# Entry threshold of the exact layer-1 softmax path, and the VectorE loops and store handshake inside that path

A Trainium2 kernel in raw Bass, reviewed for correctness before it was run.

## The reference

~~~python
import numpy as np
import jax
import jax.numpy as jnp
def _softmax(x, axis=-1):
    return jax.nn.softmax(x, axis=axis)
def _gelu(x):
    return jax.nn.gelu(x, approximate=True)
def _silu(x):
    return jax.nn.silu(x)
def _sigmoid(x):
    return jax.nn.sigmoid(x)
def _layernorm(x, axis=-1, eps=1e-05):
    m = jnp.mean(x, axis=axis, keepdims=True)
    v = jnp.var(x, axis=axis, keepdims=True)
    return (x - m) / jnp.sqrt(v + eps)
def _scatter_add(tgt, idx, src, axis=0):
    return tgt.at[idx].add(src)
def _segment_sum(src, seg, n):
    return jax.ops.segment_sum(src, seg, n)
kernel_name = 'mk_adj_resnorm_d2_adj_r2_3bf313'
def setup_inputs(seed: int=0):
    np.random.seed(seed)
    _w = jnp.asarray
    def _rec_inputs():
        import jax
        import jax.numpy as jnp
        _gk = jax.random.key(seed)
        x = -0.0005207 + 1.001 * jax.random.normal(jax.random.fold_in(_gk, 1), (4096, 128), jnp.float32)
        _w = (1.0 + jnp.arange(4096, dtype=jnp.float32)) ** (-0.5)
        _w = _w / _w.mean()
        _pij = jnp.clip(0.00390625 * _w[:, None] * _w[None, :], 0.0, 1.0)
        _a = jax.random.uniform(jax.random.fold_in(_gk, 2), (4096, 4096)) < _pij
        _af = _a.astype(jnp.float32)
        adj = _af
        return (x, adj)
    x, adj = _rec_inputs()
    def _L0_gnn_setup():
        import jax, jax.numpy as jnp
        import numpy as np
        N = 4096
        DIN = 128
        DOUT = 128
        EDGE_P = 0.004
        key = jax.random.key(seed)
        k1, k2, k3, k4, k5 = jax.random.split(key, 5)
        h = jax.random.normal(k1, (N, DIN), dtype=jnp.float32)
        adj = (jax.random.uniform(k2, (N, N)) < EDGE_P).astype(jnp.float32)
        xav_w = float(np.sqrt(6.0 / (DIN + DOUT)))
        weight = jax.random.uniform(k3, (DIN, DOUT), minval=-xav_w, maxval=xav_w, dtype=jnp.float32)
        xav_a = float(np.sqrt(6.0 / (DOUT + 1)))
        a_l = jax.random.uniform(k4, (DOUT,), minval=-xav_a, maxval=xav_a, dtype=jnp.float32)
        a_r = jax.random.uniform(k5, (DOUT,), minval=-xav_a, maxval=xav_a, dtype=jnp.float32)
        b = jnp.zeros((DOUT,), dtype=jnp.float32)
        return {'h': h, 'adj': adj, 'weight': weight, 'a_l': a_l, 'a_r': a_r, 'b': b}
    _L0_gnn_all = _L0_gnn_setup()
    _L0_gnn_in = {k: v for k, v in _L0_gnn_all.items() if k in ('weight', 'a_l', 'a_r', 'b')}
    del _L0_gnn_all
    def _L1_gnn_setup():
        import jax, jax.numpy as jnp
        import numpy as np
        N = 4096
        IN_F = 128
        OUT_F = 128
        ATTN_DIM = 2
        NEG_INF = -1e+18
        key = jax.random.key(seed)
        k1, k2, k3, k4, k5 = jax.random.split(key, 5)
        node_feats = jax.random.normal(k1, (N, IN_F), dtype=jnp.float32)
        Ahat = (jax.random.uniform(k2, (N, N)) < 0.01).astype(jnp.float32)
        Ahat = Ahat.at[jnp.arange(N), jnp.arange(N)].set(1.0)
        bound_w = 1.0 / np.sqrt(IN_F)
        bound_wa = 1.0 / np.sqrt(OUT_F)
        bound_a = 1.0 / np.sqrt(2 * ATTN_DIM)
        w = jax.random.uniform(k3, (IN_F, OUT_F), minval=-bound_w, maxval=bound_w, dtype=jnp.float32)
        w_a = jax.random.uniform(k4, (OUT_F, ATTN_DIM), minval=-bound_wa, maxval=bound_wa, dtype=jnp.float32)
        a = jax.random.uniform(k5, (2 * ATTN_DIM, 1), minval=-bound_a, maxval=bound_a, dtype=jnp.float32)
        return {'node_feats': node_feats, 'Ahat': Ahat, 'w': w, 'w_a': w_a, 'a': a}
    _L1_gnn_all = _L1_gnn_setup()
    _L1_gnn_in = {k: v for k, v in _L1_gnn_all.items() if k in ('w', 'w_a', 'a')}
    del _L1_gnn_all
    return {'x': x, 'adj': adj, 'L0_gnn_weight': _L0_gnn_in['weight'], 'L0_gnn_a_l': _L0_gnn_in['a_l'], 'L0_gnn_a_r': _L0_gnn_in['a_r'], 'L0_gnn_b': _L0_gnn_in['b'], 'L1_gnn_w': _L1_gnn_in['w'], 'L1_gnn_w_a': _L1_gnn_in['w_a'], 'L1_gnn_a': _L1_gnn_in['a']}
def reference(x, adj, L0_gnn_weight, L0_gnn_a_l, L0_gnn_a_r, L0_gnn_b, L1_gnn_w, L1_gnn_w_a, L1_gnn_a):
    import jax
    import jax.numpy as jnp
    def _L0_gnn_ref(h, adj, weight, a_l, a_r, b):
        import jax, jax.numpy as jnp
        import numpy as np
        N = 4096
        DIN = 128
        DOUT = 128
        EDGE_P = 0.004
        x = h @ weight
        el = x @ a_l
        er = x @ a_r
        mask = adj != 0
        scores = el[:, None] + er[None, :]
        attn = jnp.exp(jax.nn.leaky_relu(scores, negative_slope=0.2))
        attn = jnp.where(mask, attn, 0.0)
        denom = jnp.maximum(attn.sum(axis=-1, keepdims=True), 1e-12)
        A = attn / denom
        out = A @ x + b
        return out
    def _L1_gnn_ref(node_feats, Ahat, w, w_a, a):
        import jax, jax.numpy as jnp
        import numpy as np
        N = 4096
        IN_F = 128
        OUT_F = 128
        ATTN_DIM = 2
        NEG_INF = -1e+18
        h_prime = node_feats @ w
        h_reduced = h_prime @ w_a
        f_src = (h_reduced @ a[:ATTN_DIM]).squeeze(-1)
        f_dst = (h_reduced @ a[ATTN_DIM:]).squeeze(-1)
        e = f_src[:, None] + f_dst[None, :]
        masked_e = jnp.where(Ahat > 0, e, NEG_INF)
        attn_scores = jax.nn.softmax(masked_e, axis=-1)
        out = attn_scores @ h_prime
        return jax.nn.relu(out)
    x = _layernorm(x + _L0_gnn_ref(x, adj, L0_gnn_weight, L0_gnn_a_l, L0_gnn_a_r, L0_gnn_b), axis=-1)
    x = _layernorm(x + _L1_gnn_ref(x, adj, L1_gnn_w, L1_gnn_w_a, L1_gnn_a), axis=-1)
    return x
_drawn_inputs = setup_inputs
def setup_inputs(seed=0):
    import zlib
    import numpy as np
    out = dict(_drawn_inputs(seed))
    spreads = {'L0_gnn_b': (0.0, 0.1)}
    factors = {'L1_gnn_w_a': 4.115, 'L1_gnn_a': 8.0}
    for name, (base, spread) in spreads.items():
        noise = np.random.default_rng([zlib.crc32(name.encode()), seed]).standard_normal(out[name].shape)
        drawn = base * np.exp(spread * noise) if base else spread * noise
        out[name] = jnp.asarray(drawn.astype(out[name].dtype))
    for name, factor in factors.items():
        out[name] = (out[name] * factor).astype(out[name].dtype)
    return out
~~~

## The kernel before

This version passed the check below.

Parts that the change does not touch are left out, as marked.

~~~python
from contextlib import ExitStack
import numpy as np
import concourse.bass as bass
from concourse import mybir
ALU = mybir.AluOpType
ACT = mybir.ActivationFunctionType
F32 = mybir.dt.float32
F16 = mybir.dt.float16
BF16 = mybir.dt.bfloat16
I8 = mybir.dt.int8
I32 = mybir.dt.int32
AX = mybir.AxisListType
P = 128
N = 4096
D = 128
DA = D + 1
DV = D + 2
TILES = N // P
HALF = N // 2
HB = HALF // P
QB = HB // 2
RING = 4
AHEAD = 2
BANK = 512
PER_BANK = BANK // DA
BANKS = -(-HB // PER_BANK)
SLOTS = BANKS * PER_BANK
GROUP = 4
GROUPS = TILES // GROUP
FIN = 4
A_GROUPS = GROUPS // 2
RESIDENT = TILES // 2
SWEEPS0 = 2
L1 = 2
SLOPE = 0.2
EPS = 1e-5
TINY = 1e-12
LOG2E = 1.4426950408889634
LN2_HI = 355.0 / 512.0
LN2_LO = -2.12194440e-4
EXPONENT = 1 << 23
EXP_MASK = 0x7F800000
V_SCALE = 13
W_WIDTHS = [D + 2, D, D, D, D, P, 2, P, 1]
W_AT = [sum(W_WIDTHS[:k]) for k in range(len(W_WIDTHS) + 1)]
W_COLS = W_AT[-1]
NEG_INF = -1e18
TE_LOW, TE_HIGH = 47.0, 187.0
class Chain:
    def __init__(self, eng, sem, call, per):
        self.eng, self.sem, self.call, self.per, self.k = eng, sem, call, per, 0
    def inc(self, ins):
        self.k += 1
        ins.then_inc(self.sem, 1)
    def wait(self):
        self.eng.wait_ge(self.sem, self.call * self.per + self.k)
    def step(self, ins):
        self.inc(ins)
        self.wait()
    def end(self):
        assert self.k == self.per, (self.k, self.per)
class Tile:
    def __init__(self, w, base, i=0):
        self.w, self.base, self.i = w, base, i
        self.jt = base + i * RING
        self.n = w * TILES + self.jt
        self.slot = base % RING
        self.resident = base % 2 == 0
        self.half = base // 2 + i * (RING // 2)
        self.again_slot = base // 2 % 2
        self.n_after_ring = w > 0 or base >= RING
        self.first = isinstance(i, int) and base == 0
        self.last = isinstance(i, int) and base == TILES - 1
    def ahead(self, k):
        if self.base + k >= TILES and isinstance(self.i, int):
            return Tile(self.w + 1, self.base + k - TILES)
        return Tile(self.w, self.base + k, self.i)
def turns(eng, w, lo, n, tile, before=None):
    with eng.Fori(0, n) as i:
        if before:
            before(i)
        for u in range(RING):
            tile(Tile(w, lo + u, i))
def build(nc, adjT, adj, xT, x, weights_d, out):
    with ExitStack() as ctx:
        def sb(name, shape, dt=F32):
            return ctx.enter_context(nc.sbuf_tensor(name, shape, dt))
        def sem(name):
            return ctx.enter_context(nc.semaphore(name))
        signs = sb("signs", [P, RESIDENT, N], I8)
        adj_ring = sb("adj_ring", [P, RING, HALF])
        pair = sb("pair", [P, RING, HALF])
        pair16 = pair[:, :, :].bitcast(BF16)
        V = sb("V", [P, TILES * 2 * DV], F16)
        V_v = V[:, :].rearrange("p (t c) -> p t c", c=2 * DV)
        elb = [V[:, h * HB * 2 * DV:h * HB * 2 * DV + 2 * HALF].bitcast(F32) for h in range(2)]
        haug = sb("haug", [P, TILES, DA])
        obuf = haug[:, 0:HB, 0:D]
        fin = haug[:, HB:2 * HB, 0:D]
        xs = sb("xs", [P, TILES, D])
        read0 = sb("read0", [P, HB - BANKS // 2 * PER_BANK, D])
        xT_sb = signs[:, RESIDENT - 4:RESIDENT, :].rearrange("p t n -> p (t n)").bitcast(F32)
        weights = sb("weights", [P, W_COLS])
        w0, w0T, w1_sb, w1T_sb, bb, ident, alr, waT_f, adst_f = (
            weights[:, a:z] for a, z in zip(W_AT, W_AT[1:]))
        waT, adst = waT_f[0:2, :], adst_f[0:2, :]
        wad = sb("wad", [P, 1])
        wf = sb("wf", [P, 1])
        ones = sb("ones", [P, D])
        walb = sb("walb", [P, P])
        xmb = sb("xmb", [P, P])
        zeros = sb("zeros", [P, PER_BANK * DA], BF16)
        elr = sb("elr", [P, TILES, 2])
        Fj = sb("Fj", [P, TILES])
        fe = sb("fe", [P, 2, SLOTS])
        den = sb("den", [P, SLOTS])
        coef = sb("coef", [P, SLOTS])
        none = sb("none", [P, SLOTS])
        stats = sb("stats", [P, GROUP, 6])
        scratch = sb("scratch", [P, 2])
        mv = [sb(f"mv{k}", [P, GROUP, 2]) for k in range(2)]
        veps = [sb(f"veps{k}", [P, GROUP]) for k in range(2)]
        rstd = [sb(f"rstd{k}", [P, GROUP]) for k in range(2)]
        half_neg = sb("half_neg", [P, GROUP])
        x1n = sb("x1n", [P, GROUP, D])
        x1T = sb("x1T", [P, GROUP * P])
        xsum = sb("xsum", [P, GROUPS])
        xtot = sb("xtot", [P, 1])
        hmean = sb("hmean", [P, D])
        k_int = sb("k_int", [P, GROUP], I32)
        u1 = sb("u1", [P, GROUP])
        u2 = sb("u2", [P, GROUP])
        rj = sb("rj", [P, GROUP])
        hmax = sb("hmax", [P, GROUP])
        hmax1 = sb("hmax1", [P, GROUP])
        hexp = sb("hexp", [P, GROUP], I32)
        hinv = sb("hinv", [P, GROUP], I32)
        q = sb("q", [P, GROUP])
        kf = sb("kf", [P, TILES])
        hef = sb("hef", [P, TILES])
        te = sb("te", [P, TILES])
        tec = sb("tec", [P, TILES])
        pj = sb("pj", [P, TILES], I32)
        pj_f = pj[:, :].bitcast(F32)
        kpart = sb("kpart", [P, 1])
        k1 = sb("k1", [1, 1])
        Kb = sb("Kb", [P, 1])
        far = sb("far", [P, 2, TILES])
        far_any = sb("far_any", [P, 1])
        flag = sb("flag", [1, 1], I32)
        fb = V[:, 0:2 * N].bitcast(F32)
        hfull = haug[:, :, 0:D]
        adj_row = adj_ring[:, 0:2, :].rearrange("p a n -> p (a n)")
        e_row = pair[:, 0:2, :].rearrange("p a n -> p (a n)")
        t_row = pair[:, 2:4, :].rearrange("p a n -> p (a n)")
        wfb = sb("wfb", [P, P])
        g_max = sb("g_max", [P, 1])
        g_sum = sb("g_sum", [P, 1])
        g_rec = sb("g_rec", [P, 1])
        g_y = sb("g_y", [P, D])
        g_out = sb("g_out", [P, D])
        acc = ctx.enter_context(nc.psum_tensor("acc", [P, BANKS, BANK], F32))
        ps_t = ctx.enter_context(nc.psum_tensor("ps_t", [P, BANK], F32))
        ps_h = ctx.enter_context(nc.psum_tensor("ps_h", [P, BANK], F32))
        small = [ps_t, ps_h]
        def el_bank(c):
            return acc[:, c, :] if c < 4 else small[c % 2][:, :]
        def acc_of(block, bank0=0):
            c = block % PER_BANK * DA
            return acc[:, bank0 + block // PER_BANK, c:c + DA]
        def den_of(bank0, banks):
            return acc[:, bank0:bank0 + banks, 0:PER_BANK * DA].rearrange(
                "p k (s c) -> p k s c", c=DA)[:, :, :, D]
# ... lines 174 to 228 left out
        g_w = sem("g_w")
        g_x = sem("g_x")
        g_t = sem("g_t")
        g_tc = sem("g_tc")
        g_f = sem("g_f")
        g_fc = sem("g_fc")
        g_h = sem("g_h")
        g_hc = sem("g_hc")
        g_adj = sem("g_adj")
        g_own = sem("g_own")
# ... lines 239 to 245 left out
        g_row = sem("g_row")
        g_stored = sem("g_stored")
        BLOCKS = [HB, HB, HB, QB, QB]
        COL0 = [0, HALF, 0, HALF, HALF + QB * P]
        BANK0 = [0, 0, 0, 0, BANKS // 2]
        NBANKS = [-(-n // PER_BANK) for n in BLOCKS]
        BY_DVE = [BANKS // 2, BANKS // 2, BANKS // 2, 1, 1]
        SHARE = BY_DVE[0] * PER_BANK
        TURNS = TILES // RING
# ... lines 255 to 299 left out
        def _(sp):
# ... lines 301 to 303 left out
            def load(t):
                tiles_used(sp, t)
                sp.dma_start(adj_ring[:, t.slot, :],
                             adjT[t.w, bass.ds(t.jt, 1), :, :].rearrange("a p n -> p (a n)"))\
                  .then_inc(adj_in[t.slot], 16)
            for jt in range(RING):
                load(Tile(0, jt))
            sp.dma_start(xs[:, :, :], x.rearrange("(t p) d -> p t d", p=P)).then_inc(x_in, 16)
            turns(sp, 0, RING, TURNS - 1, load)
            turns(sp, 1, 0, TURNS, load)
            def load_again(t):
# ... lines 315 to 320 left out
                sp.dma_start(adj_ring[:, t.again_slot, 0:cols],
                             adjT[COL0[t.w] // HALF, bass.ds(t.jt, 1), :, off:off + cols]
                             .rearrange("a p n -> p (a n)")).then_inc(again_in[t.again_slot], 16)
            def odd(t):
# ... lines 325 to 342 left out
            far_nodes = sp.value_load(flag[0:1, 0:1], min_val=0, max_val=N)
            with sp.If(far_nodes > 0):
                with sp.Fori(0, TILES) as t:
                    sp.wait_ge(g_e, t * 3 + 2)
                    sp.dma_start(adj_row, adj.rearrange("(t p) n -> t p n", p=P)[bass.ds(t, 1), :, :]
                                 .rearrange("a p n -> p (a n)")).then_inc(g_adj, 16)
                    sp.wait_ge(g_row, t + 1)
                    sp.dma_start(out.rearrange("(t p) d -> t p d", p=P)[bass.ds(t, 1), :, :]
                                 .rearrange("a p d -> p (a d)"), g_out[:, :]).then_inc(g_stored, 16)
        @block.gpsimd
        def _(pool):
# ... lines 354 to 358 left out
            pool.wait_ge(w_in, 16)
            pool.tensor_tensor(xs[:, :, :], xs[:, :, :],
                               bb.unsqueeze(1).to_broadcast([P, TILES, D]), ALU.add).then_inc(xb_done, 1)
            pool.wait_ge(consts, 4)
            pool.wait_ge(xb_done, 1)
            def add_share(w):
                pool.wait_ge(freed_a, (w + 1) * (BANKS - BY_DVE[w]))
                ys = xs[:, w * HB + SHARE:(w + 1) * HB, :]
                pool.tensor_tensor(ys, ys, read0[:, 0:HB - SHARE, :], ALU.add).then_inc(y0_added, 1)
            def rsqrt(c, k=0):
                c.step(pool.tensor_tensor(rstd[k][:, :], veps[k][:, :], half_neg[:, :], ALU.pow))
            def keep(g):
                pool.wait_ge(norm_done, g + 1)
                pool.tensor_copy(xs[:, g * GROUP:(g + 1) * GROUP, :], x1n[:, :, :]).then_inc(x1_kept, 1)
            add_share(0)
            for g in range(GROUPS):
# ... lines 375 to 378 left out
                if g < A_GROUPS:
# ... lines 380 to 382 left out
                    for k in range(GROUP):
                        ins = pool.tensor_scalar(x1n[:, k, :], xs[:, g * GROUP + k, :], mv[0][:, k, 0:1],
                                                 rstd[0][:, k:k + 1], ALU.subtract, ALU.mult)
                    ins.then_inc(norm_done, 1)
# ... lines 387 to 402 left out
            far_nodes = pool.value_load(flag[0:1, 0:1], min_val=0, max_val=N)
            with pool.If(far_nodes > 0):
                with pool.Fori(0, TILES) as t:
                    pool.wait_ge(g_var, t + 1)
                    pool.tensor_tensor(rstd[0][:, :], veps[0][:, :], half_neg[:, :], ALU.pow).then_inc(g_pow, 1)
        @block.scalar
        def _(act):
# ... lines 410 to 419 left out
            def tile0(t):
                s = t.slot
                if t.resident:
                    adj_arrived(act, t)
                    act.activation(signs[:, bass.ds(t.half, 1), COL0[t.w]:COL0[t.w] + HALF]
                                   .rearrange("p a n -> p (a n)"), adj_ring[:, s, :], ACT.Sign)
                if scores_by_act(t):
                    if t.n_after_ring:
                        act.wait_ge(masked, t.n - RING + 1)
                    act.activation(pair[:, s, :], elb[t.w], ACT.Relu, bias=elr[:, bass.ds(t.jt, 1), 1])\
                       .then_inc(scored_a, 1)
                    act.wait_ge(scored_a, t.w * TURNS + t.base // RING + t.i + 1)
# ... lines 432 to 463 left out
            def scale(t):
# ... lines 465 to 467 left out
                act.activation(pair16[:, t.slot, 0:BLOCKS[t.w] * P],
                               signs[:, bass.ds(t.half, 1), cols_of(t.w)].rearrange("p a n -> p (a n)"),
                               ACT.Relu, scale=pj_f[:, bass.ds(t.jt, 1)]).then_inc(scaled_a, 1)
            for c in range(4):
                copy_el(c)
# ... lines 473 to 505 left out
            far_nodes = act.value_load(flag[0:1, 0:1], min_val=0, max_val=N)
            with act.If(far_nodes > 0):
                with act.Fori(0, GROUPS) as g:
                    act.wait_ge(g_t, g + 1)
                    act.activation(x1T[:, :], ps_t[:, :], ACT.Copy).then_inc(g_tc, 1)
                    act.wait_ge(g_f, g + 1)
                    act.activation(fb[:, bass.ds(g * BANK, BANK)], acc[:, 0, :], ACT.Copy).then_inc(g_fc, 1)
                    act.wait_ge(g_h, g + 1)
                    act.activation(hfull[:, bass.ds(g * GROUP, GROUP), :],
                                   acc[:, 1, :].rearrange("p (k d) -> p k d", d=D), ACT.Copy).then_inc(g_hc, 1)
                with act.Fori(0, TILES) as t:
                    act.wait_ge(g_e, t * 3 + 5)
                    act.activation(e_row, e_row, ACT.Exp, bias=g_max[:, 0:1], accum_out=g_sum[:, 0:1])\
# ... lines 519 to 524 left out
        def _(dve):
# ... lines 526 to 547 left out
            def score(t):
                if scores_by_act(t) or t.w == L1:
                    return
                if t.n_after_ring:
                    dve.wait_ge(masked, t.n - RING + 1)
                dve.tensor_scalar(pair[:, t.slot, :], elb[t.w], elr[:, bass.ds(t.jt, 1), 1], 0.0,
                                  ALU.add, ALU.max).then_inc(scored_v, 1)
            def mask(t):
# ... lines 556 to 564 left out
            def read_out0(w):
# ... lines 566 to 575 left out
                for n in range(SHARE):
                    y = xs[:, w * HB + n, :]
                    ins = dve.scalar_tensor_tensor(out=y, in0=acc_of(n)[:, 0:D], scalar=coef[:, n:n + 1],
                                                   in1=y, op0=ALU.mult, op1=ALU.add)
# ... lines 580 to 582 left out
            def moments(c, rows, k=0):
                dve.memset(scratch[:, 0:1], 0.0)
                for n in range(GROUP):
                    ins = dve.bn_stats(stats[:, n, :], rows(n))
                c.step(ins)
                dve.memset(scratch[:, 1:2], 0.0)
                for n in range(GROUP):
                    ins = dve.bn_aggr(mv[k][:, n, :], stats[:, n, :])
                c.step(ins)
            def variance(g):
# ... lines 593 to 597 left out
                if g % A_GROUPS == SHARE // GROUP:
                    dve.wait_ge(y0_added, g // A_GROUPS + 1)
                moments(c, lambda n: xs[:, g * GROUP + n, :])
                dve.tensor_scalar(veps[0][:, :], mv[0][:, :, 1], EPS, None, ALU.add).then_inc(var_done, 1)
                c.end()
            def norm(g):
# ... lines 604 to 606 left out
                for k in range(GROUP):
                    ins = dve.tensor_scalar(x1n[:, k, :], xs[:, g * GROUP + k, :], mv[0][:, k, 0:1],
                                            rstd[0][:, k:k + 1], ALU.subtract, ALU.mult)
                ins.then_inc(norm_done, 1)
# ... lines 611 to 666 left out
                    weigh_h(a)
                tile0(Tile(0, jt))
            dve.wait_ge(elr_copied, 11)
            turns(dve, 0, RING, TURNS - 2, tile0)
            for jt in range(TILES - RING, TILES):
                if jt == TILES - AHEAD:
                    dve.wait_ge(el_copied, N // BANK)
                tile0(Tile(0, jt))
            dve.wait_ge(fe_done, 2)
            dve.wait_ge(xb_done, 1)
            for jt in range(TILES):
                if jt == 1:
                    read_out0(0)
                for stage, g in plan0["dve"].get(jt, []):
                    stages[stage](g)
                if jt == 26:
                    dve.wait_ge(u_done, A_GROUPS)
                    dve.tensor_reduce(kpart[:, :], kf[:, 0:HB], AX.X, ALU.max).then_inc(k_part, 1)
                if jt == 30:
                    dve.wait_ge(k_row, 1)
                    dve.tensor_reduce(k1[:, :], ps_t[0:1, 0:P], AX.X, ALU.max).then_inc(k_one, 1)
                tile0(Tile(1, jt))
            c = Chain(dve, own["k"], 0, 1)
            dve.wait_ge(k_bcast, 1)
            c.step(dve.tensor_copy(Kb[:, :], ps_t[:, 256:257]))
            mask_powers(0, 0, HB)
            dve.wait_ge(p_done, 1)
            def scale(t):
                if t.resident:
                    return
                slot_free1(dve, t)
                s, cols = t.again_slot, BLOCKS[t.w] * P
                dve.wait_ge(again_in[s], 16 * ((t.w - L1) * TURNS + t.base // RING + t.i + 1))
                dve.tensor_scalar(pair16[:, t.slot, 0:cols], adj_ring[:, s, 0:cols], 0.0,
                                  pj_f[:, bass.ds(t.jt, 1)], ALU.is_gt, ALU.mult).then_inc(scaled_v, 1)
            scale(Tile(L1, 1))
            scale(Tile(L1, 3))
            read_out0(1)
            for jt in range(HB + 1):
                for stage, g in plan1["dve"].get(jt, []):
                    stages[stage](g)
                if RING <= jt < HB:
                    scale(Tile(L1, jt))
            dve.wait_ge(t_copied, GROUPS)
            dve.tensor_reduce(xtot[:, :], xsum[:, :], AX.X, ALU.add).then_inc(mean_in, 1)
            dve.wait_ge(mean_in, 1)
            dve.tensor_scalar(xmb[:, :], ones[:, :], xtot[:, 0:1], 1.0 / N, ALU.mult, ALU.mult)\
               .then_inc(mean_in, 1)
            turns(dve, L1, HB, A_GROUPS, scale, lambda i: dve.wait_ge(p_done, i + 2))
            dve.wait_ge(x1_kept, GROUPS)
            dve.wait_ge(mean_mm, 1)
            dve.tensor_scalar(hmean[:, :], ps_t[:, 0:P], 0.0, None, ALU.max).then_inc(mean_done, 1)
            dve.wait_ge(mean_done, 1)
            c = Chain(dve, own["far"], 0, 3)
            dve.tensor_scalar(far[:, 0, :], te[:, :], TE_HIGH, None, ALU.is_gt)
            c.step(dve.tensor_scalar(far[:, 1, :], te[:, :], TE_LOW, None, ALU.is_lt))
            c.step(dve.tensor_reduce(far_any[:, :], far[:, :, :], AX.XY, ALU.add))
            dve.sem_inc(far_done, 1)
            def read_out1(w):
                c = Chain(dve, own["coef"], w - L1, 2)
                nb = NBANKS[w]
                dve.wait_ge(tile_used, TILES * (w + 1))
                dve.wait_ge(freed_a, sum(NBANKS[v] - BY_DVE[v] for v in range(w)))
                c.step(dve.tensor_scalar(by_bank(none, nb), den_of(BANK0[w], nb), 0.0, None, ALU.is_equal))
                c.step(dve.tensor_tensor(by_bank(den, nb), den_of(BANK0[w], nb), by_bank(none, nb), ALU.add))
                dve.reciprocal(by_bank(coef, nb), by_bank(den, nb)).then_inc(coef_done, 1)
                dve.wait_ge(coef_done, w + 1)
                if w > L1:
                    dve.wait_ge(norm_done, GROUPS + 4)
                for n in range(BY_DVE[w] * PER_BANK):
                    ins = dve.tensor_scalar(obuf[:, (QB if w == L1 + 2 else 0) + n, :],
                                            acc_of(n, BANK0[w])[:, 0:D], coef[:, n:n + 1], 0.0,
                                            ALU.mult, ALU.max)
                    if n % PER_BANK == PER_BANK - 1:
                        ins.then_inc(freed_v, 1)
                c.end()
            def row_of(v, n):
                return v[:, bass.ds(n, 1), :].rearrange("p a d -> p (a d)")
            def last_y(g, n0, o0):
                c = Chain(dve, own["last"], g, 4)
                k = int(isinstance(g, int) and g == GROUPS - 1)
                for n in range(GROUP):
                    y = row_of(obuf, o0 + n)
                    ins = dve.scalar_tensor_tensor(out=y, in0=hmean[:, :], scalar=none[:, bass.ds(n0 + n, 1)],
                                                   in1=y, op0=ALU.mult, op1=ALU.add)
                c.step(ins)
                c.step(dve.tensor_tensor(obuf[:, bass.ds(o0, GROUP), :], obuf[:, bass.ds(o0, GROUP), :],
                                         xs[:, bass.ds(g * GROUP, GROUP), :], ALU.add))
                if not k:
                    dve.wait_ge(norm_done, g + GROUPS)
                moments(c, lambda n: row_of(obuf, o0 + n), k)
                dve.tensor_scalar(veps[k][:, :], mv[k][:, :, 1], EPS, None, ALU.add).then_inc(y_done, 1)
                c.end()
            def finish(g):
                k = int(g == GROUPS - 1)
                dve.wait_ge(rstd_done, GROUPS + g + 1)
                dve.wait_ge(stored[g % FIN], 16 * (g // FIN))
                for n in range(GROUP):
                    ins = dve.tensor_scalar(fin[:, g % FIN * GROUP + n, :], obuf[:, (g - 4) * GROUP + n, :],
                                            mv[k][:, n, 0:1], rstd[k][:, n:n + 1], ALU.subtract, ALU.mult)
                ins.then_inc(norm_done, 1)
            for w, first, groups in ((L1 + 1, 0, 4), (L1 + 2, 4, 2)):
                for jt in range(RING):
                    scale(Tile(w, jt))
                read_out1(w - 1)
                dve.wait_ge(freed_v, sum(BY_DVE[:w]))
                dve.wait_ge(freed_a, sum(NBANKS[v] - BY_DVE[v] for v in range(w)))
                turns(dve, w, RING, groups, scale, lambda i: last_y(i + first, i * GROUP, i * GROUP))
                turns(dve, w, RING + RING * groups, TURNS - 1 - groups, scale)
            read_out1(L1 + 2)
            dve.wait_ge(freed_v, sum(BY_DVE))
            for g in (6, 7):
                dve.wait_ge(freed_a, sum(n - v for n, v in zip(NBANKS, BY_DVE)) - (7 - g))
                last_y(g, (g - 6) * GROUP, QB + (g - 6) * GROUP)
            for g in (6, 7):
                finish(g)
            dve.wait_ge(far_sum, 1)
            dve.tensor_copy(flag[:, :], ps_t[0:1, 256:257]).then_inc(flag_done, 1)
            dve.wait_ge(flag_done, 1)
            for s in range(FIN):
                dve.wait_ge(stored[s], 16 * (GROUPS // FIN))
            dve.sem_inc(flag_done, 1)
            far_nodes = dve.value_load(flag[0:1, 0:1], min_val=0, max_val=N)
            with dve.If(far_nodes > 0):
                dve.tensor_scalar(wfb[:, :], ones[:, :], wf[:, 0:1], None, ALU.mult).then_inc(g_w, 1)
                with dve.Fori(0, GROUPS) as g:
                    dve.tensor_copy(x1n[:, :, :], xs[:, bass.ds(g * GROUP, GROUP), :]).then_inc(g_x, 1)
                    dve.wait_ge(g_hc, g + 1)
                    dve.memset(scratch[:, :], 0.0)
                dve.memset(scratch[:, :], 0.0).then_inc(g_e, 1)
                dve.wait_ge(g_e, 1)
                dve.memset(scratch[:, :], 0.0).then_inc(g_e, 1)
                with dve.Fori(0, TILES) as t:
                    c = Chain(dve, g_own, t, 6)
                    dve.wait_ge(g_adj, t * 16 + 16)
                    dve.scalar_tensor_tensor(out=e_row, in0=adj_row, scalar=0.0, in1=fb, op0=ALU.is_gt, op1=ALU.mult)
                    c.step(dve.tensor_scalar(t_row, adj_row, 0.0, NEG_INF, ALU.is_le, ALU.mult))
                    dve.tensor_tensor(e_row, e_row, t_row, ALU.add).then_inc(g_e, 1)
                    dve.wait_ge(g_e, t * 3 + 3)
                    dve.tensor_reduce(g_max[:, :], e_row, AX.X, ALU.max, negate=True).then_inc(g_e, 1)
                    dve.wait_ge(g_e, t * 3 + 4)
                    dve.memset(scratch[:, 0:1], 0.0).then_inc(g_e, 1)
                    dve.wait_ge(g_exp, t + 1)
                    dve.wait_ge(g_acc, t + 1)
                    c.step(dve.reciprocal(g_rec[:, :], g_sum[:, :]))
                    c.step(dve.tensor_scalar(g_y[:, :], acc[:, 0, 0:D], g_rec[:, 0:1], 0.0, ALU.mult, ALU.max))
                    c.step(dve.tensor_tensor(g_y[:, :], g_y[:, :], row_of(xs, t), ALU.add))
                    dve.memset(scratch[:, 0:1], 0.0)
                    c.step(dve.bn_stats(stats[:, 0, :], g_y[:, :]))
                    dve.memset(scratch[:, 1:2], 0.0)
                    c.step(dve.bn_aggr(mv[0][:, 0, :], stats[:, 0, :]))
                    dve.tensor_scalar(veps[0][:, :], mv[0][:, :, 1], EPS, None, ALU.add).then_inc(g_var, 1)
                    dve.wait_ge(g_pow, t + 1)
                    dve.tensor_scalar(g_out[:, :], g_y[:, :], mv[0][:, 0, 0:1], rstd[0][:, 0:1],
                                      ALU.subtract, ALU.mult).then_inc(g_row, 1)
                    dve.wait_ge(g_stored, t * 16 + 16)
                    dve.memset(scratch[:, 0:1], 0.0)
                    c.end()
        @block.tensor
        def _(pe):
            pe.wait_ge(w_in, 16)
            pe.matmul(ps_t[:, 0:2], w0T, alr, start=True, stop=True)
            pe.matmul(ps_t[:, 8:9], waT, adst, start=True, stop=True).then_inc(wa_done, 1)
            pe.wait_ge(wa_copied, 2)
            pe.matmul(ps_t[:, 16:17], w1T_sb, wad[:, :], start=True, stop=True).then_inc(wa_done, 1)
            pe.wait_ge(wa_copied, 3)
            def el_rows(c):
                if c == 4:
                    pe.wait_ge(haug_done, 11)
                if c >= 6:
                    pe.wait_ge(el_copied, c - 1)
                pe.matmul(el_bank(c), walb[:, :], xT_sb[:, c * BANK:(c + 1) * BANK],
                          start=True, stop=True).then_inc(el_done, 1)
            def h_tiles(a):
                if a >= 2:
                    pe.wait_ge(haug_done, a - 1)
                t0 = 3 * a
                for n in range(min(3, TILES - t0)):
                    if (t0 + n) % 8 == 0:
                        pe.wait_ge(xT_in[(t0 + n) // 8], 16)
                    ins = pe.matmul(small[a % 2][:, n * (D + 2):(n + 1) * (D + 2)],
                                    xT_sb[:, (t0 + n) * P:(t0 + n + 1) * P], w0, start=True, stop=True)
                ins.then_inc(h0_done, 1)
            pe.wait_ge(wa_copied, 4)
            pe.wait_ge(xT_in[0], 16)
            el_rows(0)
            el_rows(1)
            pe.wait_ge(xT_in[1], 16)
            el_rows(2)
            el_rows(3)
            for a in range(11):
                h_tiles(a)
            def clear(bank):
                pe.matmul(acc[:, bank, 0:PER_BANK * DA], zeros[:, 0:P], zeros[:, :], start=True, stop=False,
                          skip_group_check=True)
            def bank_ready(w, bank):
                if w == 0:
                    pe.wait_ge(el_copied, 4)
                else:
                    half = BANKS // 2
                    at = min(w, SWEEPS0 + 1) - 1
                    pe.wait_ge(freed_v if bank < half else freed_a, at * half + bank % half + 1)
            def tile0(t):
                pe.wait_ge(masked, t.n + 1)
                for n in range(HB):
                    if t.first and n % PER_BANK == 0:
                        bank_ready(t.w, n // PER_BANK)
                        clear(n // PER_BANK)
                    ins = pe.matmul(acc_of(n), adj_ring[:, t.slot, n * P:(n + 1) * P],
                                    haug[:, bass.ds(t.jt, 1), :].rearrange("p a d -> p (a d)"),
                                    start=False, stop=t.last, skip_group_check=True)
                ins.then_inc(tile_used, 1)
            def turn(g):
                pe.wait_ge(norm_done, g + 1)
                if g:
                    pe.wait_ge(u_done, g)
                if g == A_GROUPS:
                    pe.wait_ge(p_done, 1)
                for k in range(GROUP):
                    ins = pe.transpose(ps_t[:, k * P:(k + 1) * P], x1n[:, k, :], ident)
                ins.then_inc(t_done, 1)
            def project(g):
                pe.wait_ge(t_copied, g + 1)
                if g:
                    pe.wait_ge(v_done, g)
                for k in range(GROUP):
                    pe.matmul(ps_h[:, k * P:(k + 1) * P], x1T[:, k * P:(k + 1) * P], w1_sb,
                              start=True, stop=True)
                for k in range(GROUP):
                    ins = pe.matmul(ps_t[:, k:k + 1], x1T[:, k * P:(k + 1) * P], wf[:, :], start=True, stop=True)
                ins.then_inc(h_done, 1)
            stages = {"turn": turn, "project": project}
            for jt in range(RING):
                if jt:
                    for c in [[4, 5], [6], [7]][jt - 1]:
                        el_rows(c)
                tile0(Tile(0, jt))
            turns(pe, 0, RING, TURNS - 2, tile0)
            for jt in range(TILES - RING, TILES):
                tile0(Tile(0, jt))
            for jt in range(TILES):
                for stage, g in plan0["pe"].get(jt, []):
                    stages[stage](g)
                if jt == 28:
                    pe.wait_ge(k_part, 1)
                    pe.matmul(ps_t[0:1, 0:P], kpart[:, :], ident, start=True, stop=True).then_inc(k_row, 1)
                if jt == 30:
                    pe.wait_ge(k_one, 1)
                    pe.matmul(ps_t[:, 256:257], ones[0:1, 0:P], k1[:, :], start=True, stop=True)\
                      .then_inc(k_bcast, 1)
                tile0(Tile(1, jt))
            def tile1(t):
                pe.wait_ge(scaled_a if t.resident else scaled_v, (t.w - L1) * RESIDENT + t.half + 1)
                v = V_v[:, bass.ds(t.jt, 1), :].rearrange("p a c -> p (a c)")
                for n in range(BLOCKS[t.w]):
                    bank = BANK0[t.w] + n // PER_BANK
                    if t.first and n % PER_BANK == 0:
                        bank_ready(t.w, bank)
                        clear(bank)
                    for part in range(2):
                        ins = pe.matmul(acc_of(n, BANK0[t.w]), pair16[:, t.slot, n * P:(n + 1) * P],
                                        v[:, part * DV:part * DV + DA], start=False,
                                        stop=t.last, skip_group_check=True)
                ins.then_inc(tile_used, 1)
            pe.wait_ge(v_done, A_GROUPS)
            for jt in range(HB):
                for stage, g in plan1["pe"].get(jt, []):
                    stages[stage](g)
                tile1(Tile(L1, jt))
            turns(pe, L1, HB, A_GROUPS - 1, tile1, lambda i: pe.wait_ge(v_done, i + A_GROUPS + 1))
            pe.wait_ge(v_done, GROUPS)
            pe.wait_ge(mean_in, 2)
            pe.matmul(ps_t[:, 0:P], xmb[:, :], w1_sb, start=True, stop=True).then_inc(mean_mm, 1)
            for jt in range(TILES - RING, TILES):
                tile1(Tile(L1, jt))
            for w in (L1 + 1, L1 + 2):
                for jt in range(RING):
                    tile1(Tile(w, jt))
                turns(pe, w, RING, TURNS - 2, tile1)
                for jt in range(TILES - RING, TILES):
                    tile1(Tile(w, jt))
            pe.wait_ge(far_done, 1)
            pe.matmul(ps_t[0:1, 256:257], far_any[:, :], ones[:, 0:1], start=True, stop=True).then_inc(far_sum, 1)
            pe.wait_ge(flag_done, 2)
            far_nodes = pe.value_load(flag[0:1, 0:1], min_val=0, max_val=N)
            with pe.If(far_nodes > 0):
                pe.wait_ge(g_w, 1)
                with pe.Fori(0, GROUPS) as g:
                    pe.wait_ge(g_x, g + 1)
                    for k in range(GROUP):
                        ins = pe.transpose(ps_t[:, k * P:(k + 1) * P], x1n[:, k, :], ident)
                    ins.then_inc(g_t, 1)
                    pe.wait_ge(g_tc, g + 1)
# ... lines 960 to 963 left out
                    ins.then_inc(g_h, 1)
                with pe.Fori(0, TILES) as t:
                    pe.wait_ge(g_exp, t + 1)
                    for c in range(GROUPS + 1):
# ... lines 968 to 983 left out
def kernel(x, adj, L0_gnn_weight, L0_gnn_a_l, L0_gnn_a_r, L0_gnn_b, L1_gnn_w, L1_gnn_w_a, L1_gnn_a):
    import concourse.bacc as bacc
    from concourse.bass_utils import run_bass_kernel_spmd
    x, adj = np.asarray(x), np.asarray(adj)
# ... lines 988 to 1001 left out
    args = [nc.dram_tensor(k, v.shape, mybir.dt.from_np(v.dtype), kind="ExternalInput").ap()
            for k, v in arrays.items()]
    out = nc.dram_tensor("rows_out", (N, D), F32, kind="ExternalOutput").ap()
# ... lines 1005 to 1008 left out
~~~

## The change

The exact layer-1 path, which recomputes every output row with a row-wise fp32 softmax, should run on ordinary inputs so that it is exercised by the check. VectorE's two loops in that path are rotated so that each wait stands in front of real work, and the filler memsets at the loop ends go. The store semaphore is credited with 16 before the row loop, so the wait for the previous row's store can stand at the top of each trip. One last wait after the loop covers the final store.

~~~diff
--- before.py
+++ after.py
@@ -44,9 +44,9 @@
 W_WIDTHS = [D + 2, D, D, D, D, P, 2, P, 1]
 W_AT = [sum(W_WIDTHS[:k]) for k in range(len(W_WIDTHS) + 1)]
 W_COLS = W_AT[-1]
 NEG_INF = -1e18
-TE_LOW, TE_HIGH = 47.0, 187.0
+TE_LOW, TE_HIGH = 47.0, 0.0
 class Chain:
     def __init__(self, eng, sem, call, per):
         self.eng, self.sem, self.call, self.per, self.k = eng, sem, call, per, 0
     def inc(self, ins):
@@ -788,18 +788,21 @@
             dve.sem_inc(flag_done, 1)
             far_nodes = dve.value_load(flag[0:1, 0:1], min_val=0, max_val=N)
             with dve.If(far_nodes > 0):
                 dve.tensor_scalar(wfb[:, :], ones[:, :], wf[:, 0:1], None, ALU.mult).then_inc(g_w, 1)
-                with dve.Fori(0, GROUPS) as g:
-                    dve.tensor_copy(x1n[:, :, :], xs[:, bass.ds(g * GROUP, GROUP), :]).then_inc(g_x, 1)
+                dve.tensor_copy(x1n[:, :, :], xs[:, 0:GROUP, :]).then_inc(g_x, 1)
+                with dve.Fori(0, GROUPS - 1) as g:
                     dve.wait_ge(g_hc, g + 1)
-                    dve.memset(scratch[:, :], 0.0)
+                    dve.tensor_copy(x1n[:, :, :], xs[:, bass.ds(g * GROUP + GROUP, GROUP), :]).then_inc(g_x, 1)
+                dve.wait_ge(g_hc, GROUPS)
                 dve.memset(scratch[:, :], 0.0).then_inc(g_e, 1)
                 dve.wait_ge(g_e, 1)
                 dve.memset(scratch[:, :], 0.0).then_inc(g_e, 1)
+                dve.sem_inc(g_stored, 16)
                 with dve.Fori(0, TILES) as t:
                     c = Chain(dve, g_own, t, 6)
                     dve.wait_ge(g_adj, t * 16 + 16)
+                    dve.wait_ge(g_stored, t * 16 + 16)
                     dve.scalar_tensor_tensor(out=e_row, in0=adj_row, scalar=0.0, in1=fb, op0=ALU.is_gt, op1=ALU.mult)
                     c.step(dve.tensor_scalar(t_row, adj_row, 0.0, NEG_INF, ALU.is_le, ALU.mult))
                     dve.tensor_tensor(e_row, e_row, t_row, ALU.add).then_inc(g_e, 1)
                     dve.wait_ge(g_e, t * 3 + 3)
@@ -818,11 +821,10 @@
                     dve.tensor_scalar(veps[0][:, :], mv[0][:, :, 1], EPS, None, ALU.add).then_inc(g_var, 1)
                     dve.wait_ge(g_pow, t + 1)
                     dve.tensor_scalar(g_out[:, :], g_y[:, :], mv[0][:, 0, 0:1], rstd[0][:, 0:1],
                                       ALU.subtract, ALU.mult).then_inc(g_row, 1)
-                    dve.wait_ge(g_stored, t * 16 + 16)
-                    dve.memset(scratch[:, 0:1], 0.0)
                     c.end()
+                dve.wait_ge(g_stored, TILES * 16 + 16)
         @block.tensor
         def _(pe):
             pe.wait_ge(w_in, 16)
             pe.matmul(ps_t[:, 0:2], w0T, alr, start=True, stop=True)
~~~

## The check

The check is the build for the chip, then a run in the instruction-level simulator with its race detector on. The run must end, and the outputs must be finite and agree with the reference within bounds. The ways it can end:

A. it passes
B. a data race: two accesses to the same memory (SBUF, PSUM or DRAM) that nothing orders, a PSUM bank conflict among them
C. a semaphore race: a wait that different increments can meet, or an increment or clear that is not ordered with a wait and can change what the wait sees
D. deadlock or hang: instructions wait on each other for ever, whether the build finds the cycle, the simulator stops, or the run times out
E. NaN or inf turns up in an output or on the way
F. wrong values: finite, but they differ from the reference by more than the check allows
G. a read of memory that was never written or still holds another tile's data, or an access out of bounds
H. the build refuses the kernel: no space, an operand or instruction that the hardware rules do not allow, or a check of the builder such as low-precision accumulation
I. the chip stops the program with an error

## The review, before the run

**Path selection.** The old version passed with window 47 to 187, probably with a zero flag. `f_dst` has a standard deviation of about 4.5, so the exponents spread over roughly 50, inside that window. With `TE_HIGH = 0.0`, every node then satisfies `is_gt` and none satisfies `is_lt`. `far_any` is 32 per partition and the matmul gives 128 × 32 = 4096, exact in fp32. That equals `max_val=N`, so `value_load` sits on its bound. One node below 47 would give 4097.

**Thresholds in unseen lines.** `tec` is probably a clamp. With zero weights, `none` is 1, `den` becomes 1 and `y` falls back to `hmean`. The fast rows stay finite and are overwritten later.

**First loop (`g_x`, `g_hc`).** There is one copy before the loop and seven in `Fori(0, GROUPS - 1)`, so `g_x` reaches 8, matching PE's `g_x, g + 1`. Copy g+1 waits for `g_hc, g + 1`, so ACT has drained `ps_t` and both `acc` banks and PE has finished reading `x1n`. The last slice is 6·4+4 = 28 to 31, in bounds. `dve.wait_ge(g_hc, GROUPS)` precedes both `g_e` increments, so `fb` and `hfull` are complete before the row loop.

**`g_stored`.** The credit is 16 and 32 stores add 512, total 528, which equals `TILES * 16 + 16`. Trip t waits for 16(t+1), meaning the credit plus stores 0 to t-1. Store t cannot be issued before `g_row, t + 1`, which follows that wait on VectorE. Only one set of increments can meet each wait. The wait at the top of trip t+1 takes the place of the old one at the end of trip t.

**`g_out`, `g_y`, `rstd[0]`.** Completion of store t implies the `g_out` instruction finished. `g_out`, `g_y` and `rstd[0]` are therefore free in the next trip without the memset.

**`g_e`.** It starts at 2 and gains 3 per trip. SP waits 3t+2, VectorE 3t+3 and 3t+4, ACT 3t+5. The increment to 3t+6 needs adjacency load t+1, which SP issues after `g_row, t + 1`. No increment past its target runs beside an unmet wait.

**`adj_row`, `e_row`, `g_max`, `g_sum`.** SP reloads `adj_row` after `g_row`, past both reads. VectorE rewrites `e_row` only after `g_exp` and `g_acc` of the previous trip. `g_sum` is read by the stepped reciprocal before ACT can be released again.

**Chain.** `g_own` still has six steps: `t_row`, reciprocal, two on `g_y`, `bn_stats`, `bn_aggr`. `c.end()` holds.

**Entry to the path.** VectorE waits for all `stored[s]` before the second `flag_done`, and PE waits for 2. The old `fin` stores and the flag's read of `ps_t` precede reuse of `haug`, `out` and `ps_t`. `V`, `pair` and `acc` were released by the `tile_used`, `freed_v` and `freed_a` waits.

**Numerics.** The row-constant `f_src` cancels in the softmax. A row without edges has every score at -1e18 and yields a uniform mean, as the reference does. Relu, residual and layer norm follow in fp32.

**Least trust.** `dve.sem_inc(g_stored, 16)` puts an engine increment on a DMA semaphore. The Trainium skill's "DMA: Bandwidth & Descriptors" advises a dedicated semaphore that is zero at first DMA use. The arithmetic and ordering close here, since the credit precedes every store, but a strict tool could object. Next come the row loop's unseen PE and ACT bodies, which likely did not run in the earlier check, and the flag at its exact bound.

Chances: A 0.70, B 0.06, C 0.06, D 0.05, E 0.02, F 0.05, G 0.02, H 0.03, I 0.01.

Forecast: A

## The result

The version passed the check.

## An earlier try

An earlier version of this change failed with a data race:

~~~text
RaceCondition: Single-core race (core 0)
WRITE(scratch) without proper synchronization with prior op WRITE(scratch) which is DVE instruction #657, but this WRITE is only synchronized with DVE instructions through #656.
Prior Instruction I-2354 : DVE Memset wait:S[g_hc]>=R[DVE_tmp_2351] out=[dt.float32@scratch_set:[[2, 128], [1, 2]]] mode=Const constant=0 
Current Instruction I-2357 : DVE Memset out=[dt.float32@scratch_set:[[2, 128], [1, 2]]] mode=Const constant=0  update:S[g_e]++1
~~~

From that version to this one:

~~~diff
--- before.py
+++ after.py
@@ -783,28 +783,31 @@
             dve.wait_ge(far_sum, 1)
             dve.tensor_copy(flag[:, :], ps_t[0:1, 256:257]).then_inc(flag_done, 1)
             dve.wait_ge(flag_done, 1)
             for s in range(FIN):
                 dve.wait_ge(stored[s], 16 * (GROUPS // FIN))
             dve.sem_inc(flag_done, 1)
             far_nodes = dve.value_load(flag[0:1, 0:1], min_val=0, max_val=N)
             with dve.If(far_nodes > 0):
                 dve.tensor_scalar(wfb[:, :], ones[:, :], wf[:, 0:1], None, ALU.mult).then_inc(g_w, 1)
-                with dve.Fori(0, GROUPS) as g:
-                    dve.tensor_copy(x1n[:, :, :], xs[:, bass.ds(g * GROUP, GROUP), :]).then_inc(g_x, 1)
+                dve.tensor_copy(x1n[:, :, :], xs[:, 0:GROUP, :]).then_inc(g_x, 1)
+                with dve.Fori(0, GROUPS - 1) as g:
                     dve.wait_ge(g_hc, g + 1)
-                    dve.memset(scratch[:, :], 0.0)
+                    dve.tensor_copy(x1n[:, :, :], xs[:, bass.ds(g * GROUP + GROUP, GROUP), :]).then_inc(g_x, 1)
+                dve.wait_ge(g_hc, GROUPS)
                 dve.memset(scratch[:, :], 0.0).then_inc(g_e, 1)
                 dve.wait_ge(g_e, 1)
                 dve.memset(scratch[:, :], 0.0).then_inc(g_e, 1)
+                dve.sem_inc(g_stored, 16)
                 with dve.Fori(0, TILES) as t:
                     c = Chain(dve, g_own, t, 6)
                     dve.wait_ge(g_adj, t * 16 + 16)
+                    dve.wait_ge(g_stored, t * 16 + 16)
                     dve.scalar_tensor_tensor(out=e_row, in0=adj_row, scalar=0.0, in1=fb, op0=ALU.is_gt, op1=ALU.mult)
                     c.step(dve.tensor_scalar(t_row, adj_row, 0.0, NEG_INF, ALU.is_le, ALU.mult))
                     dve.tensor_tensor(e_row, e_row, t_row, ALU.add).then_inc(g_e, 1)
                     dve.wait_ge(g_e, t * 3 + 3)
                     dve.tensor_reduce(g_max[:, :], e_row, AX.X, ALU.max, negate=True).then_inc(g_e, 1)
                     dve.wait_ge(g_e, t * 3 + 4)
                     dve.memset(scratch[:, 0:1], 0.0).then_inc(g_e, 1)
                     dve.wait_ge(g_exp, t + 1)
                     dve.wait_ge(g_acc, t + 1)
@@ -813,21 +816,20 @@
                     c.step(dve.tensor_tensor(g_y[:, :], g_y[:, :], row_of(xs, t), ALU.add))
                     dve.memset(scratch[:, 0:1], 0.0)
                     c.step(dve.bn_stats(stats[:, 0, :], g_y[:, :]))
                     dve.memset(scratch[:, 1:2], 0.0)
                     c.step(dve.bn_aggr(mv[0][:, 0, :], stats[:, 0, :]))
                     dve.tensor_scalar(veps[0][:, :], mv[0][:, :, 1], EPS, None, ALU.add).then_inc(g_var, 1)
                     dve.wait_ge(g_pow, t + 1)
                     dve.tensor_scalar(g_out[:, :], g_y[:, :], mv[0][:, 0, 0:1], rstd[0][:, 0:1],
                                       ALU.subtract, ALU.mult).then_inc(g_row, 1)
-                    dve.wait_ge(g_stored, t * 16 + 16)
-                    dve.memset(scratch[:, 0:1], 0.0)
                     c.end()
+                dve.wait_ge(g_stored, TILES * 16 + 16)
         @block.tensor
         def _(pe):
             pe.wait_ge(w_in, 16)
             pe.matmul(ps_t[:, 0:2], w0T, alr, start=True, stop=True)
             pe.matmul(ps_t[:, 8:9], waT, adst, start=True, stop=True).then_inc(wa_done, 1)
             pe.wait_ge(wa_copied, 2)
             pe.matmul(ps_t[:, 16:17], w1T_sb, wad[:, :], start=True, stop=True).then_inc(wa_done, 1)
             pe.wait_ge(wa_copied, 3)
             def el_rows(c):
~~~

## Which parts matter

Each of these was run through the same check:

- the change without its part at lines 792 to 795 (from `with dve.Fori(0, GROUPS) as g:`) of the kernel before: failed with a data race ("RaceCondition: Single-core race (core 0) / WRITE(scratch) without proper synchronization with prior op WRITE(scratch) which is DVE instruction #657, but this WRITE is only synchronized with DVE instructions through #656. / Prior Instruction I-2354 : DVE Memset wait:S[g_hc]>=R[DVE_tmp_2351] out=[dt.float32@scratch_set:[[2, 128], [1, 2]]] mode=Const constant=0 ")
- the change without its part at lines 799 to 799 (from `with dve.Fori(0, TILES) as t:`) of the kernel before: deadlocked ("DeadlockException: Deadlock detected! / simulate(): machine quiescent with 26 timeline(s) still parked — deadlock: /   core 0 I-1034: parked on DeviceAcquire { device: Engine { engine: Activation, component: WAIT_STAGE }, role: OTHER, parts: DeviceParts { mask: 65535, mode: 0 } }")
- the change without its part at lines 822 to 825 (from `dve.wait_ge(g_stored, t * 16 + 16)`) of the kernel before: failed with a semaphore race ("SemaphoreRace: The program ends on core 0 but no engine of the core is ordered after these semaphore increments. Wait for each on core 0 before the program ends (a plain Pool drain also waits for Pool's own DMAs): /   semaphore $189 g_stored: SP (I-322) (incremented it to 528)")

## Why

**First loop.** VectorE makes one copy of `x1n` in front of the loop and seven in `with dve.Fori(0, GROUPS - 1) as g:`, so `g_x` reaches 8, the number PE waits for. Each copy in the loop stands behind `dve.wait_ge(g_hc, g + 1)`. By then PE has transposed the previous `x1n` and ScalarE has drained the banks of that group. The next copy is thus ordered against the last one without a filler.

**`scratch` after that loop.** The old loop ended each trip with `dve.memset(scratch[:, :], 0.0)`, which has no increment. The last of these is followed by `dve.memset(scratch[:, :], 0.0).then_inc(g_e, 1)`, with no wait between the two writes.

The earlier try, and the run that puts back lines 792 to 795, both stop there with the same message. The second write "is only synchronized with DVE instructions through #656", while the first is #657. Reading the code, #656 would be the copy whose `g_x` led to the awaited `g_hc`, and the memset came after it.

Now no unmarked memset stands there. The earlier writes of `scratch` in `moments` are each followed by a `c.step`, and the second memset follows `dve.wait_ge(g_e, 1)`.

**Writes of `scratch` in the row loop.** The `g_e` memset leads through ScalarE's `act.wait_ge(g_e, t * 3 + 5)` to `g_exp`, which VectorE awaits before its next write. The two later memsets are each followed by a stepped `bn_stats` or `bn_aggr`.

**The credit on `g_stored`.** In code order, VectorE's `dve.wait_ge(g_stored, t * 16 + 16)` comes first and its `.then_inc(g_row, 1)` comes later in the same trip. On SP, `sp.wait_ge(g_row, t + 1)` comes before the store that increments `g_stored`. At t = 0 the wait needs 16, and only `dve.sem_inc(g_stored, 16)` can supply it.

Without the credit, VectorE would wait for SP's store and SP for VectorE's row. The run without the part at line 799 deadlocked. That the part is this credit is read from its place in front of the row loop. The message names a parked Activation instruction; ScalarE's wait for `g_e` 5 would stand for ever in that state, with `g_e` at 2.

**Reuse of `g_out`.** In trip t the wait covers the credit and stores 0 to t-1. Store t cannot start until `g_row` reaches t+1, so no later store can meet the wait early.

**End of program.** The last store is covered by `dve.wait_ge(g_stored, TILES * 16 + 16)`, which is 16 + 32 × 16 = 528. With the part at lines 822 to 825 left out, the old end-of-trip wait is satisfied one store early because of the credit. The tool then reported `g_stored` as unordered at the end, "incremented it to 528". That confirms the total.

**What this says of the old code.** The kernel before holds the same pair of memsets and passed, so the branch very likely did not run in that check. With `TE_HIGH` at 0.0 it runs.

**Not settled.** No run shows the flag's value; 4096 is the review's arithmetic. All 32 row tiles of `out` are stored again in the branch, so this pass says little of the fast layer-1 rows. Several PE, ScalarE and `Chain` setup lines are left out above; that they hold rests on the pass.

## On a chip

The DMA page of the skill says a DMA's semaphore must be 0 at its first DMA use, and here `dve.sem_inc(g_stored, 16)` raises it to 16 before the first store, so the pass does not settle that for a chip. The VectorE page measures stale same-engine reads after writes; nothing shown says whether the two zero writes of `scratch` in the earlier try would do harm there.

## The review in hindsight

The forecast was right. The deciding steps were "The credit is 16 and 32 stores add 512, total 528", together with the remark that store t cannot be issued before `g_row, t + 1`. The run with lines 822 to 825 left out prints the same 528, and the deadlocked run fits the need for the credit.

It also saw that `dve.wait_ge(g_hc, GROUPS)` precedes both `g_e` increments, and it named the credit on a DMA semaphore as the place of least trust, a doubt the simulator did not share.

One real gap: `scratch` appears nowhere in the buffer checks, although the change removes writes to it and keeps others. That buffer is where the earlier try failed. The review says the row loop's buffers are free "without the memset" and counts `g_e`, but never asks what orders one `scratch` write behind the last. The code would have shown it: the removed `dve.memset(scratch[:, :], 0.0)` had no increment and stood right before another write of the same bytes. The kept writes are closed by the `c.step` calls in `moments` and the row loop, by `dve.wait_ge(g_e, 1)`, and by the path through `g_exp`.

## What to carry to other kernels

When a change makes a rarely taken branch run, check the whole branch as new code, since an earlier pass may never have entered it. A filler memset that carries a wait is itself a write: if it has no increment, the next write of the same bytes on the same engine can be reported as a race. When a wait moves from the end of a trip to the start, count three things: the credit that the first trip needs (or a threshold that is 0 on the first trip, where the rule that a DMA semaphore be 0 at its first DMA use stands against a credit), the increments that can meet each wait, and a final wait for the last trip's increment.
